# A change to a kernel

A Trainium2 kernel in raw Bass. Each change is traced through the code before it is run; then its result is given, and at the end why.

## The inputs

From the reference program:

~~~python
kernel_name = 'mk_metaformer_d1_conv_nchw128_r4_de9199'
_drawn_inputs = setup_inputs
def setup_inputs(seed: int=0):
    np.random.seed(seed)
    _w = jnp.asarray
    def _rec_inputs():
        import jax
        import jax.numpy as jnp
        _gk = jax.random.key(seed)
        x = -7.109e-05 + 0.9999 * jax.random.normal(jax.random.fold_in(_gk, 1), (8, 32, 64, 64), jnp.float32)
        return x
    x = _rec_inputs()
    def _L0_conv_setup():
        import jax, jax.numpy as jnp
        import numpy as np
        HEADS = 4
        DIM_HEAD = 32
        LN_EPS = 1e-05
        key = jax.random.key(seed)
        k1, k2, k3 = jax.random.split(key, 3)
        B, C, T, F = (8, 32, 64, 64)
        hidden = HEADS * DIM_HEAD
        x = jax.random.normal(k1, (B, C, T, F), dtype=jnp.float32)
        w_qkv = jax.random.normal(k2, (hidden * 3, C), dtype=jnp.float32) * (1.0 / np.sqrt(C))
        b_qkv = jnp.zeros((hidden * 3,), dtype=jnp.float32)
        w_out = jax.random.normal(k3, (C, hidden), dtype=jnp.float32) * (1.0 / np.sqrt(hidden))
        b_out = jnp.zeros((C,), dtype=jnp.float32)
        g_ln = jnp.ones((C,), dtype=jnp.float32)
        return {'x': x, 'w_qkv': w_qkv, 'b_qkv': b_qkv, 'w_out': w_out, 'b_out': b_out, 'g_ln': g_ln}
    _L0_conv_all = _L0_conv_setup()
    _L0_conv_in = {k: v for k, v in _L0_conv_all.items() if k in ('w_qkv', 'b_qkv', 'w_out', 'b_out', 'g_ln')}
    del _L0_conv_all
    def _L0_ffn_setup():
        import jax, jax.numpy as jnp
        import numpy as np
        B, N, D, C, E, K = (8, 2048, 32, 32, 8, 2)
        key = jax.random.key(seed)
        k0, k1, k2 = jax.random.split(key, 3)
        x = jax.random.normal(k0, (B, N, D), dtype=jnp.float32)
        router_w = jax.random.normal(k1, (D, E), dtype=jnp.float32) * 0.05
        router_b = jnp.zeros((E,), dtype=jnp.float32)
        expert_w = jax.random.normal(k2, (E, D, C), dtype=jnp.float32) * (1.0 / np.sqrt(D))
        expert_b = jnp.zeros((E, C), dtype=jnp.float32)
        return {'x': x, 'router_w': router_w, 'router_b': router_b, 'expert_w': expert_w, 'expert_b': expert_b}
    _L0_ffn_all = _L0_ffn_setup()
    _L0_ffn_in = {k: v for k, v in _L0_ffn_all.items() if k in ('router_w', 'router_b', 'expert_w', 'expert_b')}
    del _L0_ffn_all
    return {'x': x, 'L0_conv_w_qkv': _L0_conv_in['w_qkv'], 'L0_conv_b_qkv': _L0_conv_in['b_qkv'], 'L0_conv_w_out': _L0_conv_in['w_out'], 'L0_conv_b_out': _L0_conv_in['b_out'], 'L0_conv_g_ln': _L0_conv_in['g_ln'], 'L0_ffn_router_w': _L0_ffn_in['router_w'], 'L0_ffn_router_b': _L0_ffn_in['router_b'], 'L0_ffn_expert_w': _L0_ffn_in['expert_w'], 'L0_ffn_expert_b': _L0_ffn_in['expert_b']}
def setup_inputs(seed=0):
    import zlib
    import numpy as np
    out = dict(_drawn_inputs(seed))
    spreads = {'L0_conv_b_qkv': (0.0, 2.0),
     'L0_conv_b_out': (0.0, 0.1),
     'L0_conv_g_ln': (1.0, 0.2),
     'L0_ffn_router_b': (0.0, 0.1),
     'L0_ffn_expert_b': (0.0, 0.1)}
    factors = {'L0_conv_w_qkv': 8.0, 'L0_conv_w_out': 8.0}
    for name, (base, spread) in spreads.items():
        noise = np.random.default_rng([zlib.crc32(name.encode()), seed]).standard_normal(out[name].shape)
        drawn = base * np.exp(spread * noise) if base else spread * noise
        out[name] = jnp.asarray(drawn.astype(out[name].dtype))
    for name, factor in factors.items():
        out[name] = (out[name] * factor).astype(out[name].dtype)
    return out
~~~

## The kernel

This version passes the check below. Parts that the changes do not touch are left out, as marked.

~~~python
import concourse.bass as bass
from concourse import mybir
from contextlib import ExitStack
NB, C, N = 8, 32, 4096
HEADS, DH = 4, 32
CH = HEADS * DH
P = 128
G = N // P
J = P // C
T = G // J
E = 8
EPS = 1e-5
EPS_IN = 1e-6
SCALE = DH ** -0.5
QMAX, NORM, KMAX, GATE = 4, 8, 4, 8
QEXP, XT, STACK, KEXP, OUTU = 8, 2, 4, 8, 2
LAST = 26
STEPS = range(LAST)
AT_QEXP = (0, 1, 2, 3, 4, 5, 6, 7)
AT_ATTEND = (2, 3, 4, 5, 6, 7, 8, 9)
AT_HEADS = (3, 5, 7, 9)
AT_SQUARE2 = 10
AT_X2 = 13
AT_CENTER3 = 16
AT_SCALE3 = 21
AT_RSTD2 = (11, 12, 12, 13)
AT_MEAN3 = 15
AT_SQUARE3 = 18
AT_RSTD3 = (18, 19, 19, 20)
AT_SPLIT3 = 22
AT_STACK3 = (0, 1, 2, 3)
AT_ROUTER = 4
AT_ROUTE = (4, 5, 5, 6, 6, 7)
AT_RESIDUAL = 5
AT_E2 = 6
AT_GATES = 7
AT_EXPERTS = (8, 9, 10, 11, 12, 14, 15, 17)
AT_OUT = (9, 10, 11, 12, 13, 15, 16, 18)
AT_XT = (18, 19)
AT_MEAN1 = 20
AT_CENTER1 = 20
AT_SQUARE1 = 21
AT_RSTD1 = (22, 23, 23, 24)
AT_SCALE1 = 0
AT_SPLIT1 = 2
AT_STACK1 = (8, 9, 10, 11)
AT_KMAX = (9, 10, 11, 12)
AT_KROW = 13
AT_KROW_TURN = 14
AT_KROW_ADD = 15
AT_QMAX = (12, 13, 14, 15)
AT_QROWS_TURN = (15, 17)
AT_QROWS_COPY = (16, 18)
AT_KEXP = (16,17,18,19,20,20,21,21)
AT_SUMS = (17,18,19,20,21,22,22,23)
AT_CONTEXT = (23,24,25)
AT_CONTEXT_TURN = (24,25)
EKS = 4
GATEDS = 4
SETUP_V = 34
def build(nc, x, w_qkv, b_qkv, w_out, b_out, g_ln, router_w, router_b, expert_w, expert_b, out):
    f32, f16, u32, i32 = mybir.dt.float32, mybir.dt.float16, mybir.dt.uint32, mybir.dt.int32
    ALU, ACT, AX = mybir.AluOpType, mybir.ActivationFunctionType, mybir.AxisListType
    x_v = x.rearrange("b c (j t) f -> b j c (t f)", j=J)
    out_v = out.rearrange("b c (j t) f -> b j c (t f)", j=J)
    ctx = ExitStack()
    with ctx:
        def sb(name, shape, dt=f32):
            return ctx.enter_context(nc.sbuf_tensor(name, shape, dt))
        def sem(name):
            return ctx.enter_context(nc.semaphore(name))
        ident = sb("ident", [P, P])
        ident16 = sb("ident16", [P, P], f16)
        ones = sb("ones", [P, P])
        headmask = sb("headmask", [P, HEADS, C])
        ctxscale = sb("ctxscale", [P, HEADS, C])
        ctxbias = sb("ctxbias", [P, HEADS, C])
        bout_rep = sb("bout_rep", [P, C])
        bout_mean = sb("bout_mean", [P, 1])
        bout_centered = sb("bout_centered", [P, C])
        g_rep = sb("g_rep", [P, C])
        u_mean = sb("u_mean", [C + 1, HEADS])
        maxpick = sb("maxpick", [P, 16, CH], f16)
        rank = sb("rank", [P, G, E])
        row_high = sb("row_high", [P, 1])
        row_low = sb("row_low", [P, 1])
        w_nat = sb("w_nat", [P, 3, C])
        b_nat = sb("b_nat", [P, 3])
        qk_nat = sb("qk_nat", [P, 2, P])
        v_nat = sb("v_nat", [P, C + 1])
        wo_nat = sb("wo_nat", [C, P])
        wo_block = sb("wo_block", [P, HEADS, C])
        u_mat = sb("u_mat", [C + 1, P])
        NW = 2 * CH + E * C + E
        w_rows = sb("w_rows", [P, NW])
        w_high = sb("w_high", [P, NW], f16)
        w_low = sb("w_low", [P, NW], f16)
        w_stack = sb("w_stack", [P, NW], f16)
        groups = [(0, 2 * CH), (2 * CH, 2 * CH + E * C), (2 * CH + E * C, NW)]
        amax = sb("amax", [P, 3])
        gmax = sb("gmax", [3, 1])
        gpow = sb("gpow", [3, 1])
        gdiag = sb("gdiag", [3, 3])
        wscale = sb("wscale", [P, 3])
        winv = sb("winv", [P, 3])
        ws_q = w_stack[:, 0:CH]
        ws_k = w_stack[:, CH:2 * CH]
        ws_e = w_stack[:, 2 * CH:2 * CH + E * C]
        ws_r = w_stack[:, 2 * CH + E * C:NW]
        x_in = sb("x_in", [P, N // J])
        x_tok = sb("x_tok", [P, 2, G * C])
        LN = (1, 2, 3)
        centered = {k: sb(f"centered{k}", [P, G * C]) for k in LN}
        squares = {k: sb(f"squares{k}", [P, G * C]) for k in LN}
        nsum = {k: sb(f"nsum{k}", [P, G]) for k in LN}
        nmean = {k: sb(f"nmean{k}", [P, G]) for k in LN}
        vsum = {k: sb(f"vsum{k}", [P, G]) for k in LN}
        vari = {k: sb(f"vari{k}", [P, G]) for k in LN}
        root = {k: sb(f"root{k}", [P, G]) for k in LN}
        rr = {k: sb(f"rr{k}", [P, G]) for k in LN}
        ru = {k: sb(f"ru{k}", [P, G]) for k in LN}
        rstd = {k: sb(f"rstd{k}", [P, G]) for k in LN}
        xhat = sb("xhat", [P, G, C + 1])
        xhat3 = sb("xhat3", [P, G, C])
        parts = {k: sb(f"parts{k}", [P, G, P], f16) for k in (1, 3)}
        stack = {k: sb(f"stack{k}", [P, N], f16) for k in (1, 3)}
        kmax = sb("kmax", [P, KMAX])
        nkmax = sb("nkmax", [P, 1])
        kmax_nat = sb("kmax_nat", [P, P], f16)
        ws_kmax = sb("ws_kmax", [P, CH], f16)
        ek = sb("ek", [P, EKS, 4, CH])
        gnat = sb("gnat", [P, P])
        grec = sb("grec", [P, 1])
        gtr = sb("gtr", [C + 1, P])
        mix = sb("mix", [P, P])
        mixz = sb("mixz", [P, P + HEADS])
        nqmax = sb("nqmax", [P, 2, 16 * HEADS])
        qmax_nat = sb("qmax_nat", [P, 2, 2, 16 * HEADS], f16)
        qmax_tr = sb("qmax_tr", [P, 2, P], f16)
        eq = sb("eq", [P, EKS, 4 * P])
        zrec = sb("zrec", [P, 2, 4, HEADS])
        heads = sb("heads", [P, G, CH])
        pairs = sb("pairs", [P, G, 2 * C])
        scaled = sb("scaled", [P, G * C])
        gained = sb("gained", [P, G * C])
        x2 = sb("x2", [P, G * C])
        residual = sb("residual", [P, G * C])
        logit = sb("logit", [P, G, E])
        logit2 = sb("logit2", [P, G, E])
        tie1 = sb("tie1", [P, G, E])
        tie2 = sb("tie2", [P, G, E])
        one1 = sb("one1", [P, G, E])
        one2 = sb("one2", [P, G, E])
        gates = sb("gates", [P, G, E])
        top1 = sb("top1", [P, G])
        top2 = sb("top2", [P, G])
        pick1 = sb("pick1", [P, G])
        pick2 = sb("pick2", [P, G])
        gap = sb("gap", [P, G])
        e2 = sb("e2", [P, G])
        den = sb("den", [P, G])
        g1 = sb("g1", [P, G])
        g2 = sb("g2", [P, G])
        gated = sb("gated", [P, GATEDS, E, 4, C])
        y_out = sb("y_out", [P, N // J])
        wide = ctx.enter_context(nc.psum_tensor("wide", [P, 2, 1024], f32))
        narrow = ctx.enter_context(nc.psum_tensor("narrow", [P, 2, 512], f32))
        sums = ctx.enter_context(nc.psum_tensor("sums", [P, 512], f32))
        small = ctx.enter_context(nc.psum_tensor("small", [P, 512], f32))
        loaded = sem("weights_loaded")
        made = sem("constants_made")
        setup_v = sem("setup_vector_steps")
        setup_t = sem("setup_tensor_steps")
        x_loaded = sem("x_loaded")
        stored = sem("stored")
        wide_full, wide_free = sem("wide_full"), sem("wide_free")
        narrow_full, narrow_free = sem("narrow_full"), sem("narrow_free")
        small_full, small_free = sem("small_full"), sem("small_free")
        mean_ready = {k: sem(f"mean_ready{k}") for k in (1, 3)}
        center_ready = {k: sem(f"center_ready{k}") for k in LN}
        square_ready = {k: sem(f"square_ready{k}") for k in LN}
        rstd_ready = {k: sem(f"rstd_ready{k}") for k in LN}
        xhat_ready = {k: sem(f"xhat_ready{k}") for k in LN}
        high_ready = {k: sem(f"high_ready{k}") for k in (1, 3)}
        parts_ready = {k: sem(f"parts_ready{k}") for k in (1, 3)}
        kmax_nat_ready = sem("kmax_nat_ready")
        ek_used = sem("ek_used")
        mixz_ready = sem("mixz_ready")
        qmax_nat_ready = sem("qmax_nat_ready")
        x2_ready = sem("x2_ready")
        residual_ready = sem("residual_ready")
        gap_ready, e2_ready = sem("gap_ready"), sem("e2_ready")
        probs_ready, gates_ready = sem("probs_ready"), sem("gates_ready")
        gated_used = sem("gated_used")
        out_full = sem("out_full")
        y_ready = sem("y_ready")
        y_free = sem("y_free")
        ln1_v, kq_v = sem("layernorm1_vector_steps"), sem("key_query_vector_steps")
        norm_v = sem("normalise_vector_steps")
        ln23_v, route_v = sem("layernorm23_vector_steps"), sem("route_vector_steps")
        heads_p, ln2_p, gates_p = sem("heads_pool_steps"), sem("layernorm2_pool_steps"), sem("gates_pool_steps")
        LN1_V, KQ_V, LN23_V, ROUTE_V = 10, 5, 19, 14
        class Chain:
            def __init__(self, eng, s, base):
                self.eng, self.s, self.base, self.n = eng, s, base, 0
            def inc(self, ins):
                ins.then_inc(self.s, 1)
                self.n += 1
                return self
            def wait(self):
                self.eng.wait_ge(self.s, self.base + self.n)
        class Places:
            def __init__(self, i, cur, prev, nxt, ahead):
                if isinstance(i, int):
                    a, b, c, d = (min(max(i + k, 0), NB) for k in (2, 1, 0, -1))
                    self.w, self.n, self.s = 8 * b + 8 * c + 8 * d, 2 * a + 12 * b + 8 * c + 4 * d, 6 * b + d
                else:
                    self.w, self.n, self.s = 24 * i, 26 * i + 12, 7 * i + 5
                w = n = s = 0
                self.qexp, self.norm, self.gate, self.kmax, self.qmax = {}, {}, {}, {}, {}
                self.xt, self.kexp, self.stack = {}, {}, {1: {}, 3: {}}
                if prev:
                    self.logit, s = s, s + 1
                if nxt:
                    self.ktr, self.qtr, self.ctx, self.gtr, self.mix = s, s + 1, s + 3, s + 4, s + 5
                for step in STEPS:
                    for there, table, at in ((ahead, self.xt, AT_XT), (prev, self.stack[3], AT_STACK3),
                                             (cur, self.qexp, AT_QEXP), (nxt, self.stack[1], AT_STACK1),
                                             (nxt, self.kexp, AT_KEXP)):
                        for unit, its_step in enumerate(at):
                            if there and its_step == step:
                                table[unit], n = n, n + 1
                    for there, table, at in ((cur, self.norm, AT_ATTEND), (prev, self.gate, AT_EXPERTS),
                                             (nxt, self.kmax, AT_KMAX), (nxt, self.qmax, AT_QMAX)):
                        for unit, its_step in enumerate(at):
                            if there and its_step == step:
                                table[unit], w = w, w + 1
        def run(engine, iteration):
            iteration(-2, False, False, False, True)
            iteration(-1, False, False, True, True)
            iteration(0, True, False, True, True)
            with engine.Fori(1, NB - 2) as i:
                iteration(i, True, True, True, True)
            iteration(NB - 2, True, True, True, False)
            iteration(NB - 1, True, True, False, False)
            iteration(NB, False, True, False, False)
        def units(there, at, step):
            return [unit for unit, its_step in enumerate(at) if there and its_step == step]
        def wait_slot(eng, free, at, slots):
            if isinstance(at, int) and at < slots:
                return
            eng.wait_ge(free, at - slots + 1)
        block = ctx.enter_context(nc.Block())
        @block.sync
        def _(sp):
            def load(b):
                sp.dma_start(x_in[:, :], x_v[bass.ds(b, 1)].rearrange("b j c i -> (b j) c i")).then_inc(x_loaded, 16)
            load(0)
            sp.dma_start(w_nat[:, :, :], w_qkv.rearrange("(s p) c -> p s c", p=P)).then_inc(loaded, 16)
            sp.dma_start(b_nat[:, :], b_qkv.rearrange("(s p) -> p s", p=P),
                         allow_slow_non_contiguous=True).then_inc(loaded, 16)
            sp.dma_start(wo_nat[:, :], w_out).then_inc(loaded, 16)
            sp.dma_start(bout_rep[:, :], b_out.partition_broadcast(P)).then_inc(loaded, 16)
            sp.dma_start(g_rep[:, :], g_ln.partition_broadcast(P)).then_inc(loaded, 16)
            sp.wait_ge(made, 1)
            lo, hi = groups[1]
            for r in range(3):
                rows = slice(C * r, C * r + C)
                sp.dma_start(w_rows[rows, lo:hi].rearrange("d (e c) -> d e c", e=E),
                             expert_w.rearrange("e d c -> d e c")).then_inc(loaded, 16)
                sp.dma_start(w_rows[rows, hi:NW], router_w).then_inc(loaded, 16)
            for r in (96, 97):
                sp.dma_start(w_rows[r:r + 1, lo:hi],
                             expert_b.rearrange("e c -> (e c)").unsqueeze(0)).then_inc(loaded, 16)
                sp.dma_start(w_rows[r:r + 1, hi:NW], router_b.unsqueeze(0)).then_inc(loaded, 16)
            def store(b):
                sp.wait_ge(y_ready, OUTU * b + OUTU)
                sp.dma_start(out_v[bass.ds(b, 1)].rearrange("b j c i -> (b j) c i"), y_out[:, :]).then_inc(stored, 16)
                sp.wait_ge(stored, 16 * b + 16)
                sp.sem_inc(y_free, 1)
            def load_next(b):
                sp.wait_ge(mean_ready[1], b)
                load(b)
            sp.sem_inc(y_free, 1)
            load_next(1)
            load_next(2)
            with sp.Fori(1, NB - 2) as i:
                load_next(i + 2)
                store(i - 1)
            for b in range(NB - 3, NB):
                store(b)
        @block.gpsimd
        def _(pool):
            nc.gpsimd.memset(w_rows[:], 0.0).then_inc(made, 1)
            nc.gpsimd.memset(ones[:], 1.0).then_inc(made, 1)
            nc.gpsimd.memset(maxpick[:], 0.0).then_inc(made, 1)
            nc.gpsimd.memset(qk_nat[:], 0.0).then_inc(made, 1)
            nc.gpsimd.memset(kmax_nat[:], 0.0).then_inc(made, 1)
            nc.gpsimd.memset(gnat[:], 0.0).then_inc(made, 1)
            nc.gpsimd.memset(xhat[:, :, C:C + 1], 1.0).then_inc(made, 1)
            for k in (1, 3):
                nc.gpsimd.memset(parts[k][:, :, 96:P], 1.0).then_inc(made, 1)
            pool.wait_ge(made, 9)
            nc.gpsimd.affine_select(out=ident[:], in_=ones[:], pattern=[[-1, P]], compare_op=ALU.is_equal,
                                    fill=0.0, base=0, channel_multiplier=1).then_inc(made, 1)
            nc.gpsimd.affine_select(out=ident16[:], in_=ones[:], pattern=[[-1, P]], compare_op=ALU.is_equal,
                                    fill=0.0, base=0, channel_multiplier=1).then_inc(made, 1)
            nc.gpsimd.affine_select(out=headmask[:], in_=ones[:].rearrange("p (h c) -> p h c", h=HEADS),
                                    pattern=[[-DH, HEADS], [0, C]], compare_op=ALU.is_ge,
                                    fill=0.0, base=0, channel_multiplier=1).then_inc(made, 1)
            nc.gpsimd.affine_select(out=maxpick[:].rearrange("p t (h d) -> p t h d", h=HEADS),
                                    in_=maxpick[:].rearrange("p t (h d) -> p t h d", h=HEADS),
                                    pattern=[[-HEADS, 16], [-1, HEADS], [0, DH]], compare_op=ALU.not_equal,
                                    fill=1.0, base=0, channel_multiplier=1).then_inc(made, 1)
            nc.gpsimd.affine_select(out=row_high[:], in_=ones[:, 0:1], pattern=[[0, 1]], compare_op=ALU.is_ge,
                                    fill=0.0, base=63, channel_multiplier=-1).then_inc(made, 1)
            nc.gpsimd.affine_select(out=row_low[:], in_=ones[:, 0:1], pattern=[[0, 1]], compare_op=ALU.is_ge,
                                    fill=0.0, base=-64, channel_multiplier=1).then_inc(made, 1)
            pool.wait_ge(made, 15)
            nc.gpsimd.affine_select(out=headmask[:], in_=headmask[:], pattern=[[DH, HEADS], [0, C]],
                                    compare_op=ALU.is_ge, fill=0.0, base=DH - 1,
                                    channel_multiplier=-1).then_inc(made, 1)
            nc.gpsimd.affine_select(out=maxpick[:].rearrange("p t (h d) -> p t h d", h=HEADS),
                                    in_=maxpick[:].rearrange("p t (h d) -> p t h d", h=HEADS),
                                    pattern=[[-HEADS, 16], [-1, HEADS], [0, DH]], compare_op=ALU.not_equal,
                                    fill=1.0, base=-64, channel_multiplier=1).then_inc(made, 1)
            nc.gpsimd.affine_select(out=row_high[:], in_=row_high[:], pattern=[[0, 1]], compare_op=ALU.not_equal,
                                    fill=1.0, base=-96, channel_multiplier=1).then_inc(made, 1)
            nc.gpsimd.affine_select(out=row_low[:], in_=row_low[:], pattern=[[0, 1]], compare_op=ALU.is_ge,
                                    fill=0.0, base=95, channel_multiplier=-1).then_inc(made, 1)
            pool.wait_ge(made, 19)
            nc.gpsimd.affine_select(out=row_low[:], in_=row_low[:], pattern=[[0, 1]], compare_op=ALU.not_equal,
                                    fill=1.0, base=-97, channel_multiplier=1).then_inc(made, 1)
            nc.gpsimd.iota(rank[:], pattern=[[0, G], [-1, E]], base=E, channel_multiplier=0,
                           allow_small_or_imprecise_dtypes=True).then_inc(made, 1)
            def per_tile(stat):
                return stat[:].unsqueeze(2).broadcast_to([P, G, C])
            def tiles(flat):
                return flat.rearrange("p (g c) -> p g c", c=C)
            def center(k, src, b):
                pool.wait_ge(mean_ready[k], b + 1)
                nc.gpsimd.tensor_tensor(tiles(centered[k][:]), tiles(src), per_tile(nmean[k]),
                                        ALU.add).then_inc(center_ready[k], 1)
            def scale(k, dst, b):
                pool.wait_ge(rstd_ready[k], b + 1)
                return nc.gpsimd.tensor_tensor(dst, tiles(centered[k][:]), per_tile(rstd[k]), ALU.mult)
            def over_experts(stat):
                return stat[:].unsqueeze(2).broadcast_to([P, G, E])
            def make_gates(c, g):
                pool.wait_ge(probs_ready, g + 1)
                c.inc(nc.gpsimd.tensor_tensor(one1[:], one1[:], over_experts(g1), ALU.mult))
                c.inc(nc.gpsimd.tensor_tensor(one2[:], one2[:], over_experts(g2), ALU.mult))
                c.wait()
                nc.gpsimd.tensor_tensor(gates[:], one1[:], one2[:], ALU.add).then_inc(gates_ready, 1)
            def sum_heads(pos, c, f, q):
                pool.wait_ge(wide_free, pos.w + pos.norm[2 * q + 1] + 1)
                here = slice(8 * q, 8 * q + 8)
                c.inc(nc.gpsimd.tensor_tensor(pairs[:, here, :], heads[:, here, 0:2 * C], heads[:, here, 2 * C:4 * C],
                                              ALU.add))
                c.wait()
                c.inc(nc.gpsimd.tensor_tensor(tiles(centered[2][:])[:, here, :], pairs[:, here, 0:C],
                                              pairs[:, here, C:2 * C], ALU.add))
                c.wait()
                nc.gpsimd.tensor_tensor(tiles(gained[:])[:, here, :], tiles(centered[2][:])[:, here, :],
                                        g_rep[:].unsqueeze(1).broadcast_to([P, 8, C]),
                                        ALU.mult).then_inc(center_ready[2], 1)
# ... lines 367 to 394 left out
        def _(act):
            act.wait_ge(setup_v, SETUP_V)
            def square(k, b):
                act.wait_ge(center_ready[k], 4 * b + 4 if k == 2 else b + 1)
                nc.scalar.activation(squares[k][:], centered[k][:], ACT.Square).then_inc(square_ready[k], 1)
            def copy_stack(k, pos, u):
                act.wait_ge(narrow_full, pos.n + pos.stack[k][u] + 1)
                nc.scalar.copy(stack[k][:, 1024 * u:1024 * u + 1024],
                               narrow[:, pos.stack[k][u] % 2, :].bitcast(f16)).then_inc(narrow_free, 1)
            def high_parts(k, b, src):
                act.wait_ge(xhat_ready[k], b + 1)
                nc.scalar.copy(parts[k][:, :, 0:C], src).then_inc(high_ready[k], 1)
                nc.scalar.copy(parts[k][:, :, 2 * C:3 * C], src).then_inc(parts_ready[k], 1)
            def key_exp(pos, n, u):
                act.wait_ge(narrow_full, pos.n + pos.kexp[u] + 1)
                if not (isinstance(n, int) and KEXP * n + u < EKS):
                    act.wait_ge(ek_used, KEXP * n + u - EKS + 1)
                nc.scalar.activation(ek[:, u % EKS, :, :].rearrange("p a b -> p (a b)"),
                                     narrow[:, pos.kexp[u] % 2, :], ACT.Exp,
                                     scale=wscale[:, 0:1]).then_inc(narrow_free, 1)
            def query_exp(pos, u):
                act.wait_ge(narrow_full, pos.n + pos.qexp[u] + 1)
                if u >= EKS:
                    act.wait_ge(wide_full, pos.w + pos.norm[u - EKS] + 1)
                nc.scalar.activation(eq[:, u % EKS, :], narrow[:, pos.qexp[u] % 2, :], ACT.Exp,
                                     scale=wscale[:, 0:1]).then_inc(narrow_free, 1)
            def copy_output(g, u):
                act.wait_ge(out_full, OUTU * g + u + 1)
                if u == 0:
                    act.wait_ge(y_free, g + 1)
                nc.scalar.copy(y_out[:, 512 * u:512 * u + 512], sums[:, :]).then_inc(y_ready, 1)
            def iteration(i, cur, prev, nxt, ahead):
                f, g, n, m, pos = i, i - 1, i + 1, i + 2, Places(i, cur, prev, nxt, ahead)
                for step in STEPS:
                    for u in units(ahead, AT_XT, step):
# ... lines 430 to 432 left out
                        nc.scalar.copy(x_tok[:, m % 2, 512 * u:512 * u + 512],
                                       narrow[:, pos.xt[u] % 2, :]).then_inc(narrow_free, 1)
                    for u in units(prev, AT_STACK3, step):
                        copy_stack(3, pos, u)
# ... lines 437 to 457 left out
                    if cur and step == AT_SQUARE3:
                        square(3, f)
                    for u in units(nxt, AT_KEXP, step):
                        key_exp(pos, n, u)
                    if prev and step in AT_OUT[3::4]:
# ... lines 463 to 467 left out
        def _(dve):
# ... lines 469 to 529 left out
            def tiles(flat):
                return flat.rearrange("p (g c) -> p g c", c=C)
            def over_experts(stat):
                return stat[:].unsqueeze(2).broadcast_to([P, G, E])
            def mean(k, c, src):
                c.inc(nc.vector.tensor_reduce(nsum[k][:], tiles(src), AX.X, ALU.add, negate=True))
                c.wait()
                nc.vector.tensor_scalar(nmean[k][:], nsum[k][:], 1.0 / C, None, ALU.mult).then_inc(mean_ready[k], 1)
# ... lines 538 to 568 left out
            def low_part(k, b, src):
                dve.wait_ge(high_ready[k], b + 1)
                nc.vector.tensor_tensor(parts[k][:, :, C:2 * C], src, parts[k][:, :, 0:C],
                                        ALU.subtract).then_inc(parts_ready[k], 1)
            def query_max(pos, c, u):
                half = u // 2
                dve.wait_ge(wide_full, pos.w + pos.qmax[u] + 1)
                nc.vector.tensor_reduce(nqmax[:, half, 32 * (u % 2):32 * (u % 2) + 32],
                                        wide[:, pos.qmax[u] % 2, :].rearrange("p (a d) -> p a d", d=DH),
                                        AX.X, ALU.max, negate=True).then_inc(wide_free, 1)
                if u % 2:
                    dve.wait_ge(wide_free, pos.w + pos.qmax[u] + 1)
                    c.inc(nc.vector.tensor_copy(qmax_nat[:, half, 0, :], nqmax[:, half, :]))
                    c.wait()
                    nc.vector.tensor_tensor(qmax_nat[:, half, 1, :], nqmax[:, half, :], qmax_nat[:, half, 0, :],
                                            ALU.subtract).then_inc(qmax_nat_ready, 1)
            def copy_query_max(pos, half):
                dve.wait_ge(small_full, pos.s + pos.qtr + half + 1)
                nc.vector.tensor_copy(qmax_tr[:, half, :],
                                      small[:, 0:P // 2].bitcast(f16)).then_inc(small_free, 1)
            def normalise(pos, c, u):
                dve.wait_ge(wide_full, pos.w + pos.norm[u] + 1)
                src = wide[:, pos.norm[u] % 2, :].rearrange("p (t c) -> p t c", t=4)
                c.inc(nc.vector.reciprocal(zrec[:, u % 2, :, :], src[:, :, P:P + HEADS]))
                c.wait()
                nc.vector.tensor_tensor(
                    heads[:, 4 * u:4 * u + 4, :].rearrange("p t (h c) -> p t h c", h=HEADS),
                    src[:, :, 0:P].rearrange("p t (h c) -> p t h c", h=HEADS),
                    zrec[:, u % 2, :, :].unsqueeze(3).broadcast_to([P, 4, HEADS, C]),
                    ALU.mult).then_inc(wide_free, 1)
            def key_max(pos, u):
                dve.wait_ge(wide_full, pos.w + pos.kmax[u] + 1)
                nc.vector.tensor_reduce(kmax[:, u:u + 1], wide[:, pos.kmax[u] % 2, :], AX.X,
                                        ALU.max).then_inc(wide_free, 1)
            def key_max_parts(pos, c):
                dve.wait_ge(wide_free, pos.w + pos.kmax[KMAX - 1] + 1)
                c.inc(nc.vector.tensor_reduce(nkmax[:], kmax[:], AX.X, ALU.max, negate=True))
                c.wait()
                c.inc(nc.vector.tensor_copy(kmax_nat[:, 98:99], nkmax[:]))
                c.wait()
                nc.vector.tensor_tensor(kmax_nat[:, 99:100], nkmax[:], kmax_nat[:, 98:99],
                                        ALU.subtract).then_inc(kmax_nat_ready, 1)
            def weights_with_key_max(pos):
                dve.wait_ge(small_full, pos.s + pos.ktr + 1)
                nc.vector.tensor_tensor(ws_kmax[:], ws_k, small[:, 0:P // 2].bitcast(f16),
                                        ALU.add).then_inc(small_free, 1)
            def context(pos, c, n, part):
                if part == 0:
                    dve.wait_ge(small_full, pos.s + pos.ctx + 1)
                    c.inc(nc.vector.reciprocal(grec[:], small[:, C:C + 1]))
                    c.wait()
                    nc.vector.tensor_scalar(gnat[:, 0:C + 1], small[:, 0:C + 1], grec[:], None,
                                            ALU.mult).then_inc(small_free, 1)
                elif part == 1:
                    dve.wait_ge(small_full, pos.s + pos.gtr + 1)
                    nc.vector.tensor_copy(gtr[:], small[0:C + 1, 0:P]).then_inc(small_free, 1)
                else:
                    dve.wait_ge(small_full, pos.s + pos.mix + 1)
                    nc.vector.tensor_tensor(mix[:], small[:, 0:P], ctxscale[:].rearrange("p h c -> p (h c)"),
                                            ALU.mult).then_inc(small_free, 1)
                    dve.wait_ge(small_free, pos.s + pos.mix + 1)
                    nc.vector.tensor_tensor(mixz[:, 0:P], mix[:], ctxbias[:].rearrange("p h c -> p (h c)"),
                                            ALU.add).then_inc(mixz_ready, 1)
            def route(pos, c, g, part):
                def step(ins):
                    c.inc(ins)
                    c.wait()
                if part == 0:
                    dve.wait_ge(small_free, pos.s + pos.logit + 1)
                    step(nc.vector.tensor_reduce(top1[:], logit[:], AX.X, ALU.max))
                    step(nc.vector.tensor_tensor(tie1[:], logit[:], over_experts(top1), ALU.is_equal))
                elif part == 1:
                    step(nc.vector.tensor_tensor(tie1[:], tie1[:], rank[:], ALU.mult))
                    step(nc.vector.tensor_reduce(pick1[:], tie1[:], AX.X, ALU.max))
                elif part == 2:
                    step(nc.vector.tensor_tensor(one1[:], tie1[:], over_experts(pick1), ALU.is_equal))
                    step(nc.vector.scalar_tensor_tensor(logit2[:].rearrange("p g e -> p (g e)"),
                                                        one1[:].rearrange("p g e -> p (g e)"), -3.0e38,
                                                        logit[:].rearrange("p g e -> p (g e)"), ALU.mult, ALU.add))
                elif part == 3:
                    step(nc.vector.tensor_reduce(top2[:], logit2[:], AX.X, ALU.max))
                    nc.vector.tensor_tensor(gap[:], top2[:], top1[:], ALU.subtract).then_inc(gap_ready, 1)
                    step(nc.vector.tensor_tensor(tie2[:], logit2[:], over_experts(top2), ALU.is_equal))
                elif part == 4:
                    step(nc.vector.tensor_tensor(tie2[:], tie2[:], rank[:], ALU.mult))
                    step(nc.vector.tensor_reduce(pick2[:], tie2[:], AX.X, ALU.max))
                    step(nc.vector.tensor_tensor(one2[:], tie2[:], over_experts(pick2), ALU.is_equal))
                elif part == 5:
                    dve.wait_ge(e2_ready, g + 1)
                    step(nc.vector.tensor_scalar(den[:], e2[:], 1.0, None, ALU.add))
                    step(nc.vector.reciprocal(g1[:], den[:]))
                    step(nc.vector.tensor_scalar(g1[:], g1[:], wscale[:, 1:2], None, ALU.mult))
                    nc.vector.tensor_tensor(g2[:], g1[:], e2[:], ALU.mult).then_inc(probs_ready, 1)
            def gate(pos, g, u):
                dve.wait_ge(wide_full, pos.w + pos.gate[u] + 1)
                if u == 0:
                    dve.wait_ge(gates_ready, g + 1)
                if u >= GATEDS:
                    dve.wait_ge(gated_used, GATE * g + u - GATEDS + 1)
                nc.vector.tensor_tensor(
                    gated[:, u % GATEDS, :, :, :].rearrange("p e t c -> p t e c"),
                    wide[:, pos.gate[u] % 2, :].rearrange("p (t e c) -> p t e c", t=4, e=E),
                    gates[:, 4 * u:4 * u + 4, :].unsqueeze(3).broadcast_to([P, 4, E, C]),
                    ALU.mult).then_inc(wide_free, 1)
            def iteration(i, cur, prev, nxt, ahead):
                f, g, n, m, pos = i, i - 1, i + 1, i + 2, Places(i, cur, prev, nxt, ahead)
                c1, ckq, cn = Chain(dve, ln1_v, LN1_V * m), Chain(dve, kq_v, KQ_V * n), Chain(dve, norm_v, NORM * f)
                c23, cr = Chain(dve, ln23_v, LN23_V * f), Chain(dve, route_v, ROUTE_V * g)
                for step in STEPS:
                    if ahead and step == AT_MEAN1:
                        dve.wait_ge(narrow_free, pos.n + pos.xt[XT - 1] + 1)
                        mean(1, c1, x_tok[:, m % 2, :])
                    for u in units(cur, AT_ATTEND, step):
                        normalise(pos, cn, u)
                    for part in units(nxt, AT_CONTEXT, step):
                        context(pos, ckq, n, part)
                    for part in units(ahead, AT_RSTD1, step):
                        inverse_root(1, c1, m, EPS_IN, part)
                    for part in units(prev, AT_ROUTE, step):
                        route(pos, cr, g, part)
                    if nxt and step == AT_SPLIT1:
                        low_part(1, n, xhat[:, :, 0:C])
                    for u in units(prev, AT_EXPERTS, step):
                        gate(pos, g, u)
                    for u in units(nxt, AT_KMAX, step):
                        key_max(pos, u)
                    if nxt and step == AT_KROW:
                        key_max_parts(pos, ckq)
                    for u in units(nxt, AT_QMAX, step):
                        query_max(pos, ckq, u)
                    if nxt and step == AT_KROW_ADD:
                        weights_with_key_max(pos)
                    for part in units(cur, AT_RSTD2, step):
                        inverse_root(2, c23, f, EPS, part)
                    if cur and step == AT_MEAN3:
                        dve.wait_ge(x2_ready, f + 1)
                        mean(3, c23, x2[:])
                    for half in units(nxt, AT_QROWS_COPY, step):
                        copy_query_max(pos, half)
                    for part in units(cur, AT_RSTD3, step):
                        inverse_root(3, c23, f, EPS, part)
                    if cur and step == AT_SPLIT3:
                        low_part(3, f, xhat3[:])
                assert not ahead or c1.n == LN1_V, c1.n
                assert not nxt or ckq.n == KQ_V, ckq.n
                assert not cur or c23.n == LN23_V, c23.n
                assert not prev or cr.n == ROUTE_V, cr.n
            run(dve, iteration)
        @block.tensor
        def _(pe):
            def mm(dst, lhs, rhs, start=True, stop=True):
                return nc.tensor.matmul(dst, lhs, rhs, start=start, stop=stop)
            def tr(dst, src, idt, start=True, stop=True):
                return nc.tensor.matmul(dst, src, idt, is_transpose=True, start=start, stop=stop)
            pe.wait_ge(made, 11)
            pe.wait_ge(setup_v, 7)
            for s in range(2):
                tr(wide[:, 0, P * s:P * s + P], qk_nat[:, s, :], ident[:])
            tr(wide[:, 0, 256:256 + C], wo_nat[:, :], ident[0:C, 0:C]).then_inc(setup_t, 1)
            pe.wait_ge(setup_v, 18)
            tr(wide[0:3, 1, 0:P], amax[:, :], ident[:])
            mm(wide[0:C + 1, 1, 512:512 + P], v_nat[:, :],
               wo_block[:].rearrange("p h c -> p (h c)")).then_inc(setup_t, 1)
            pe.wait_ge(setup_v, 25)
            mm(wide[:, 0, 0:3], ones[0:3, :], gdiag[:, :]).then_inc(setup_t, 1)
            pe.wait_ge(setup_v, SETUP_V)
            def to_tokens(pos, m, u):
                if u == 0:
                    pe.wait_ge(x_loaded, 16 * m + 16)
                wait_slot(pe, narrow_free, pos.n + pos.xt[u], 2)
                for t in range(4):
                    ins = tr(narrow[:, pos.xt[u] % 2, P * t:P * t + P],
                             x_in[:, 512 * u + P * t:512 * u + P * t + P], ident[:])
                ins.then_inc(narrow_full, 1)
            def query_logits_by_token(pos, u):
                wait_slot(pe, wide_free, pos.w + pos.qmax[u], 2)
                for t in range(8):
                    tile = P * (8 * u + t)
                    ins = mm(wide[:, pos.qmax[u] % 2, P * t:P * t + P], stack[1][:, tile:tile + P], ws_q)
                ins.then_inc(wide_full, 1)
            def query_max_rows(pos, n, half):
                pe.wait_ge(qmax_nat_ready, 2 * n + half + 1)
                wait_slot(pe, small_free, pos.s + pos.qtr + half, 1)
                tr(small[:, 0:P // 2].bitcast(f16),
                   qmax_nat[:, half, :, :].rearrange("p a b -> p (a b)"), ident16[:]).then_inc(small_full, 1)
            def attend(pos, u):
                pe.wait_ge(narrow_free, pos.n + pos.qexp[u] + 1)
                wait_slot(pe, wide_free, pos.w + pos.norm[u], 2)
                for t in range(4):
                    ins = mm(wide[:, pos.norm[u] % 2, 256 * t:256 * t + P + HEADS],
                             eq[:, u % EKS, P * t:P * t + P], mixz[:, :])
                ins.then_inc(wide_full, 1)
            def query_logits(pos, u):
                half = u // 4
                wait_slot(pe, narrow_free, pos.n + pos.qexp[u], 2)
                slot = pos.qexp[u] % 2
                mm(narrow[:, slot, :], ws_q, stack[1][:, 512 * u:512 * u + 512], stop=False)
                for t in range(4):
                    ins = mm(narrow[:, slot, P * t:P * t + P], maxpick[:, 4 * (u % 4) + t, :],
                             qmax_tr[:, half, :], start=False, stop=(t == 3))
                ins.then_inc(narrow_full, 1)
            def make_stack(k, pos, b, u):
                if u == 0:
                    pe.wait_ge(parts_ready[k], 2 * b + 2)
                wait_slot(pe, narrow_free, pos.n + pos.stack[k][u], 2)
                for t in range(8):
                    ins = tr(narrow[:, pos.stack[k][u] % 2, P // 2 * t:P // 2 * t + P // 2].bitcast(f16),
                             parts[k][:, 8 * u + t, :], ident16[:])
                ins.then_inc(narrow_full, 1)
            def key_logits_by_channel(pos, u):
                pe.wait_ge(narrow_free, pos.n + pos.stack[1][u] + 1)
                wait_slot(pe, wide_free, pos.w + pos.kmax[u], 2)
                for h in range(2):
                    at = 1024 * u + 512 * h
                    ins = mm(wide[:, pos.kmax[u] % 2, 512 * h:512 * h + 512], ws_k, stack[1][:, at:at + 512])
                ins.then_inc(wide_full, 1)
            def key_logits_by_token(pos, u):
                if u == 0:
                    pe.wait_ge(small_free, pos.s + pos.ktr + 1)
                wait_slot(pe, narrow_free, pos.n + pos.kexp[u], 2)
                for t in range(4):
                    tile = P * (4 * u + t)
                    ins = mm(narrow[:, pos.kexp[u] % 2, P * t:P * t + P], stack[1][:, tile:tile + P], ws_kmax[:])
                ins.then_inc(narrow_full, 1)
            def sum_context(pos, n, u):
                pe.wait_ge(narrow_free, pos.n + pos.kexp[u] + 1)
                if u == 0:
                    wait_slot(pe, small_free, pos.s + pos.ctx, 1)
                for t in range(4):
                    ins = mm(small[:, 0:C + 1], ek[:, u % EKS, t, :], xhat[:, 4 * u + t, :],
                             start=(u == 0 and t == 0), stop=(u == KEXP - 1 and t == 3))
                ins.then_inc(ek_used, 1)
                if u == KEXP - 1:
                    pe.wait_ge(ek_used, KEXP * n + KEXP)
                    pe.sem_inc(small_full, 1)
            def key_max_row(pos, f):
                pe.wait_ge(kmax_nat_ready, f + 1)
                wait_slot(pe, small_free, pos.s + pos.ktr, 1)
                tr(small[:, 0:P // 2].bitcast(f16), kmax_nat[:, :], ident16[:]).then_inc(small_full, 1)
            def mix_context(pos, part):
                if part == 0:
                    wait_slot(pe, small_free, pos.s + pos.gtr, 1)
                    tr(small[:, 0:P], gnat[:, :], ident[:]).then_inc(small_full, 1)
                else:
                    pe.wait_ge(small_free, pos.s + pos.gtr + 1)
                    mm(small[:, 0:P], gtr[:, :], u_mat[:, :]).then_inc(small_full, 1)
            def router(pos):
                pe.wait_ge(narrow_free, pos.n + pos.stack[3][STACK - 1] + 1)
                wait_slot(pe, small_free, pos.s + pos.logit, 1)
                for t in range(G):
                    ins = mm(small[:, E * t:E * t + E], stack[3][:, P * t:P * t + P], ws_r)
                ins.then_inc(small_full, 1)
            def experts(pos, u):
                wait_slot(pe, wide_free, pos.w + pos.gate[u], 2)
                for t in range(4):
                    tile = P * (4 * u + t)
                    ins = mm(wide[:, pos.gate[u] % 2, 256 * t:256 * t + 256], stack[3][:, tile:tile + P], ws_e)
                ins.then_inc(wide_full, 1)
            def add_experts(pos, g, v):
                pe.wait_ge(wide_free, pos.w + pos.gate[v] + 1)
                if v == 0:
                    pe.wait_ge(residual_ready, g + 1)
                if v % 4 == 0:
                    if not (isinstance(g, int) and g == 0 and v == 0):
                        pe.wait_ge(y_ready, OUTU * g + v // 4)
                dst = sums[:, P * (v % 4):P * (v % 4) + P]
                for e in range(E):
                    ins = tr(dst, gated[:, v % GATEDS, e, :, :].rearrange("p t c -> p (t c)"), ident[:], start=(e == 0), stop=False)
                ins.then_inc(gated_used, 1)
                ins = tr(dst, residual[:, P * v:P * v + P], ident[:], start=False, stop=True)
                if v % 4 == 3:
                    ins.then_inc(out_full, 1)
            def iteration(i, cur, prev, nxt, ahead):
                f, g, n, m, pos = i, i - 1, i + 1, i + 2, Places(i, cur, prev, nxt, ahead)
                for step in STEPS:
                    for u in units(ahead, AT_XT, step):
                        to_tokens(pos, m, u)
                    for u in units(prev, AT_STACK3, step):
                        make_stack(3, pos, g, u)
                    for u in units(cur, AT_QEXP, step):
                        query_logits(pos, u)
                    for u in units(nxt, AT_STACK1, step):
                        make_stack(1, pos, n, u)
                    if prev and step == AT_ROUTER:
                        router(pos)
                    for u in units(nxt, AT_KEXP, step):
                        key_logits_by_token(pos, u)
                    for u in units(cur, AT_ATTEND, step):
# ... lines 857 to 859 left out
                    for u in units(prev, AT_EXPERTS, step):
                        experts(pos, u)
                    for u in units(nxt, AT_KMAX, step):
                        key_logits_by_channel(pos, u)
                    if nxt and step == AT_KROW_TURN:
                        key_max_row(pos, n)
                    for u in units(nxt, AT_QMAX, step):
                        query_logits_by_token(pos, u)
                    for u in units(prev, AT_OUT, step):
                        add_experts(pos, g, u)
                    for half in units(nxt, AT_QROWS_TURN, step):
                        query_max_rows(pos, n, half)
                    for u in units(nxt, AT_SUMS, step):
                        sum_context(pos, n, u)
                    for part in units(nxt, AT_CONTEXT_TURN, step):
                        mix_context(pos, part)
            run(pe, iteration)
_INS = ['x', 'L0_conv_w_qkv', 'L0_conv_b_qkv', 'L0_conv_w_out', 'L0_conv_b_out', 'L0_conv_g_ln',
        'L0_ffn_router_w', 'L0_ffn_router_b', 'L0_ffn_expert_w', 'L0_ffn_expert_b']
def kernel(**inputs):
# ... lines 880 to 885 left out
    for name in _INS:
        a = _np.ascontiguousarray(inputs[name])
        arrays[f"in_{name}_dram"] = a
        args.append(nc.dram_tensor(f"in_{name}_dram", a.shape, _mybir.dt.from_np(a.dtype), kind="ExternalInput").ap())
    out = nc.dram_tensor("out_dram", (8, 32, 64, 64), _mybir.dt.float32, kind="ExternalOutput").ap()
# ... lines 891 to 894 left out
~~~

## The check

Each version is built for the chip and then run in the instruction-level simulator with its race detector on. The run must end, and the outputs must be finite and agree with the reference within bounds. A version can fail by a data race, a semaphore race, a deadlock, NaN or inf, wrong values, a read of memory that it has not written, or a refusal by the build. The simulator fills memory that was never written with NaN and refuses most reads of bytes that still belong to an earlier tile. The race detector takes semaphore waits and drains, with what follows from them, as order. Queue order serves between TensorE's matmuls and transposes, except in the row-tile case below; on another engine it does not order a compute instruction's write after an earlier compute instruction's read, whatever the distance. It also counts as data races, when nothing orders them, two engines on one PSUM bank and 32-partition quadrant, reads included; two matmuls from different row tiles of one tiling mode into one bank and quadrant; and two Pool instructions in which different Q7 cores both read or both write the same 16 partitions, the cores being counted from each operand's start partition. A wait on an engine's compute instruction covers its earlier compute instructions. Most reads of SBUF or PSUM bytes last written under another tensor's name are refused, padding included.

## Change 1, to the kernel above

~~~diff
--- before.py
+++ after.py
@@ -44,15 +44,15 @@
 AT_SCALE1 = 0
 AT_SPLIT1 = 2
 AT_STACK1 = (8, 9, 10, 11)
-AT_KMAX = (9, 10, 11, 12)
-AT_KROW = 13
-AT_KROW_TURN = 14
-AT_KROW_ADD = 15
-AT_QMAX = (12, 13, 14, 15)
-AT_QROWS_TURN = (15, 17)
-AT_QROWS_COPY = (16, 18)
-AT_KEXP = (16,17,18,19,20,20,21,21)
-AT_SUMS = (17,18,19,20,21,22,22,23)
+AT_KMAX = (11, 12, 13, 14)
+AT_KROW = 14
+AT_KROW_TURN = 15
+AT_KROW_ADD = 16
+AT_QMAX = (9, 10, 11, 12)
+AT_QROWS_TURN = (12, 13)
+AT_QROWS_COPY = (13, 14)
+AT_KEXP = (17, 17, 18, 18, 19, 20, 21, 21)
+AT_SUMS = (18, 18, 19, 19, 20, 21, 22, 22)
 AT_CONTEXT = (23,24,25)
 AT_CONTEXT_TURN = (24,25)
 EKS = 4
@@ -222,7 +222,7 @@
                 if prev:
                     self.logit, s = s, s + 1
                 if nxt:
-                    self.ktr, self.qtr, self.ctx, self.gtr, self.mix = s, s + 1, s + 3, s + 4, s + 5
+                    self.qtr, self.ktr, self.ctx, self.gtr, self.mix = s, s + 2, s + 3, s + 4, s + 5
                 for step in STEPS:
                     for there, table, at in ((ahead, self.xt, AT_XT), (prev, self.stack[3], AT_STACK3),
                                              (cur, self.qexp, AT_QEXP), (nxt, self.stack[1], AT_STACK1),
@@ -741,6 +741,7 @@
                              x_in[:, 512 * u + P * t:512 * u + P * t + P], ident[:])
                 ins.then_inc(narrow_full, 1)
             def query_logits_by_token(pos, u):
+                pe.wait_ge(narrow_free, pos.n + pos.stack[1][u] + 1)
                 wait_slot(pe, wide_free, pos.w + pos.qmax[u], 2)
                 for t in range(8):
                     tile = P * (8 * u + t)
~~~

### Trace

1. The hunks.
   - Hunk 1 (step tables): `AT_QMAX` moves to 9..12, ahead of `AT_KMAX` at 11..14. The key row moves to 14/15/16 and the query rows to (12,13)/(13,14). `AT_KEXP` and `AT_SUMS` are packed closer. This touches slot numbering in `wide` and `narrow`, and the order of use of `small`.
   - Hunk 2: in `small`, `qtr` now takes s, s+1 and `ktr` takes s+2. `ctx`, `gtr` and `mix` keep their numbers.
   - Hunk 3: `query_logits_by_token` gains a wait on `narrow_free` for stack unit u.

2. `wide` numbering. `Places` numbers each step as norm, gate, kmax, qmax. TensorE issues attend, experts, key logits, query logits; VectorE runs `normalise`, `gate`, `key_max`, `query_max`.
   - Middle trip, local numbers: steps 2..8 hold norm 0..6 and, at step 8, gate 0, so indices 0..7. Step 9 holds norm7=8, gate1=9, qmax0=10. Step 10: gate2=11, qmax1=12. Step 11: gate3=13, kmax0=14, qmax2=15. Step 12: gate4=16, kmax1=17, qmax3=18. Step 13: kmax2=19. Step 14: gate5=20, kmax3=21. Steps 15 and 17: gates 22 and 23.
   - That is 24, equal to `24 * i`. Both engines use these numbers in this order.
   - Every printed `wide_free` increment is VectorE's, so `wait_slot` at index-1 means the same slot's previous reader is done. Bank sharing is closed by that wait.

3. Does query work now read `stack[1]` before it is written? Unit u reads tiles 8u..8u+7, columns 1024u..1024u+1023, which is exactly what `copy_stack` writes for unit u. The new `pe.wait_ge(narrow_free, pos.n + pos.stack[1][u] + 1)` waits for that ScalarE copy. Stack unit u is issued at step 8+u and the query matmul at 9+u, so the producer is ahead on TensorE's queue. Later readers in `key_logits_by_token` come after all four waits. The wait expression has the form `key_logits_by_channel` uses, so the loop index poses no new case.

4. Could that wait hang? ScalarE's stack copy lines are partly left out. The earlier `AT_KMAX` at 9..12 carried the same wait on the same units at the same steps, so TensorE asks ScalarE for nothing sooner than before. `square(2, f)` at step 10 needs Pool's head sums, which need `normalise` 7 at VectorE step 9; VectorE reaches that with TensorE step 9's attend, which precedes the query matmul in that step.

5. `small`, one slot. TensorE issue: logit (4), qtr0 (12), qtr1 (13), ktr (15), ctx (18..22), gtr (24), mix (25). The numbers are s for logit, then +1, +2, +3, +4, +5, +6.
   - qtr0 needs `qmax_nat_ready` 2n+1, given by VectorE at step 10.
   - qtr1 needs 2n+2 (VectorE step 12) and the half 0 copy (VectorE step 13). VectorE's step 13 first takes kmax2, issued by TensorE at step 13 before `query_max_rows`. No circle there.
   - ktr needs `kmax_nat_ready` and the half 1 copy, both at VectorE step 14. TensorE issues qtr1 at 13, so that copy can run.
   - VectorE step 16 adds the row; TensorE step 17 waits `small_free` at ktr+1. ctx = ktr+1, so `wait_slot` for sums is met by that same increment.

6. Other waits in steps 11..15 that could close a circle. TensorE's add_experts v=4 at step 13 waits for `copy_output` u=0 (ScalarE, step 12), which waits v=3 at TensorE step 12. v=3 needs gate3, VectorE step 11. VectorE's gate4 at step 12 needs `gated_used` from v=0, TensorE step 9. VectorE's mean3 at 15 needs Pool's x2, which follows rstd2 at steps 11..13; the `inverse_root` body is left out, but its steps are unchanged and lie after the step's gates and maxima. Each edge points backward.

7. `narrow` in steps 17..21. Let kexp0=a; then kexp1=a+1, xt0=a+2, kexp2=a+3, kexp3=a+4, xt1=a+5, kexp4=a+6, kexp5=a+7, kexp6=a+8, kexp7=a+9. ScalarE's printed order within a step is xt first, `key_exp` later, matching TensorE.
   - kexp3 needs xt0 freed; kexp2 needs kexp1 freed. Both are earlier on ScalarE.
   - `ek` has four slots: u=4 (step 19) waits `ek_used` 8n+1, from sum 0 at TensorE step 18. u=5 needs sum 1 (18), u=6 and u=7 need sums 2 and 3 (19).
   - Before sum 0, TensorE step 18 issues kexp2, kexp3 and add_experts v=7. kexp3 waits only for xt0. v=7 needs gate7 from VectorE step 17. ScalarE's `copy_output` u=1 follows kexp2/3 and waits for v=7, which is not behind anything on ScalarE past xt0.
   - ScalarE's `square(3, f)` at 18 needs Pool's center from mean3 at VectorE step 15, already past.
   - sum 7 at step 22 waits kexp7 from 21. No hang appears.

8. Accumulation in `small`. Sums run from step 18 to 22 with one `start`. Between them TensorE writes only `narrow` (xt, kexp) and `sums` (v=7). No other `start` clears that bank. By the Trainium skill's PSUM page a first matmul's clear covers its own 2 KiB bank only, so the neighbours do not disturb the group.

9. Reuse on one engine, where queue order gives no write-after-read.
   - `nqmax` and `qmax_nat`: the last read of `nqmax` raises `qmax_nat_ready`, TensorE waits it and raises `small_full`, and VectorE waits that in `copy_query_max` before the next batch.
   - `qmax_tr`: the next write, at step 13, waits a TensorE transpose issued after query_logits at 0..7. Its readers in the next trip follow TensorE's ktr slot wait, which needs qtr1+1 on `small_free`.
   - `kmax`, `nkmax`, `kmax_nat`: the reduction of `kmax` is waited in `ckq`; the rest close through `small_full` of ktr. `ws_kmax` is rewritten only after a later ktr transpose.

10. Chain `ckq`: order is now query half 0, half 1, two key steps, one context step: 1+1+2+1=5=`KQ_V`. Each `c.wait` uses the running count, so the reordering keeps the values right.

11. First and last trips. At i=-1 there is no cur or prev: qmax0=0, qmax1=1, kmax0=2, qmax2=3, kmax1=4, qmax3=5, kmax2=6, kmax3=7, eight as the base expects, qtr at s=0. At i=6, without xt, `kexp` numbers are consecutive. At i=7 none of the moved work runs.

12. `xhat` reuse: sums end at step 22, before `context` part 0 at VectorE 23, which waits `small_full`; `rstd_ready[1]` comes after it at step 24, ahead of Pool's next rewrite. Values: query maxima depend only on `ws_q` and `stack[1]`, so computing them before the key maxima changes no arithmetic.

13. Weighing: no fault was found. The riskiest new access is the early read of `stack[1]` by the query matmul, closed by the added `narrow_free` wait. The remaining doubt lies in left-out ScalarE and Pool lines. The forecast is a pass.

Verdict before the run: it passes the check (chance of passing: 93 in 100).

### Result

The version passed the check.

## Why change 1 passed

A near version read memory that it had not written, or went out of bounds:

~~~text
RuntimeError: Attempt to read data for sbuf tensor stack1 (id: 74) accessed memory that's uninitialized
~~~

From that version to this one:

~~~diff
--- before.py
+++ after.py
@@ -45,13 +45,13 @@
 AT_SPLIT1 = 2
 AT_STACK1 = (8, 9, 10, 11)
-AT_KMAX = (11,12,13,14)
+AT_KMAX = (11, 12, 13, 14)
 AT_KROW = 14
 AT_KROW_TURN = 15
 AT_KROW_ADD = 16
 AT_QMAX = (9, 10, 11, 12)
-AT_QROWS_TURN = (12,13)
-AT_QROWS_COPY = (13,14)
-AT_KEXP = (17,17,18,18,19,20,21,21)
-AT_SUMS = (18,18,19,19,20,21,22,22)
+AT_QROWS_TURN = (12, 13)
+AT_QROWS_COPY = (13, 14)
+AT_KEXP = (17, 17, 18, 18, 19, 20, 21, 21)
+AT_SUMS = (18, 18, 19, 19, 20, 21, 22, 22)
 AT_CONTEXT = (23,24,25)
 AT_CONTEXT_TURN = (24,25)
@@ -742,4 +742,5 @@
                 ins.then_inc(narrow_full, 1)
             def query_logits_by_token(pos, u):
+                pe.wait_ge(narrow_free, pos.n + pos.stack[1][u] + 1)
                 wait_slot(pe, wide_free, pos.w + pos.qmax[u], 2)
                 for t in range(8):
~~~

The place most easily broken is the early read of `stack[1]`. With `AT_QMAX = (9, 10, 11, 12)` each unit's query matmul runs two steps before the same unit of `key_logits_by_channel`, now at 11..14. In the kernel before the change, key unit u at steps 9..12 waited `pe.wait_ge(narrow_free, pos.n + pos.stack[1][u] + 1)` on TensorE, and the query matmuls at 12..15 came after all four of those waits, so they needed none of their own.

The move takes that cover away. The added wait of the same form in `query_logits_by_token` restores it: unit u reads tiles 8u..8u+7, columns 1024u..1024u+1023, which are the columns `copy_stack` writes before raising `narrow_free`.

The near version has the same step numbers (its table lines differ only in spacing) and lacks this wait. Its message, an uninitialized read of `stack1`, fits: `make_stack` of unit u at step 8+u only fills `narrow`, and nothing makes the query matmul wait for ScalarE's copy. The message names the tensor, not the instruction; the query matmul is the reader, since the wait is the only effective difference and the other matmuls that read `stack[1]` in the first trip come after the waits in `key_logits_by_channel`.

The deciding rule is from the code: engines run independently, so a consumer needs a semaphore wait from which the producer's completion follows, here the wait on `narrow_free`. The Trainium skill's architecture page says the same.

The trace in hindsight. The deciding step is 3, with 4 for the absence of a hang; the near version's message confirms the risk named there.

Recounted: the `wide` indices of step 2 come to 24, the `small` numbers agree with `Places`, and `ckq` is 1+1+2+1=5.

Step 9 is incomplete in "The next write, at step 13, waits a TensorE transpose issued after query_logits at 0..7". `AT_QROWS_COPY = (13, 14)`, so the half 1 write is at step 14; the argument holds for both. Step 8 is false in placing v=7 between the sums: TensorE issues `add_experts` v=7 in step 18 before sum 0, as step 7 says, so only `narrow` is written between them and the conclusion stands.

Steps 4, 6 and 7 lean on left-out ScalarE and Pool lines. The pass settles for the simulator that these waits do not hang; a chip run is not run.

To carry over. When a reader is moved ahead of another reader of the same buffer on one engine, check whether the later one relied on the earlier one's semaphore wait, and whether the moved reader now carries that wait for exactly the columns it reads.
